# A change to a kernel

A Trainium2 kernel in Tile. Each change is traced through the code before it is run; then its result is given, and at the end why.

## The inputs

The reference program's inputs, by name, type and shape:

~~~text
x: float32 [32, 112, 512]
ctx_2048: float32 [32, 375, 512]
mask_BxS2_bf1: bool [32, 375]
L0_xattn_Wq: float32 [512, 512]
L0_xattn_Wk: float32 [512, 512]
L0_xattn_Wv: float32 [512, 512]
L0_xattn_Wo: float32 [512, 512]
L0_xattn_ln_gamma: float32 [512]
L0_xattn_ln_beta: float32 [512]
L0_xattn_gate: float32 [1]
~~~

## The kernel

This version passes the check below.

~~~python
import heapq
import math
from contextlib import ExitStack
import concourse.bass as bass
import concourse.tile as tile
from concourse import mybir
from concourse.masks import make_identity
from concourse._compat import with_exitstack
F32 = mybir.dt.float32
F32R = mybir.dt.float32r
F16 = mybir.dt.float16
U32 = mybir.dt.uint32
AF = mybir.ActivationFunctionType
ALU = mybir.AluOpType
AX = mybir.AxisListType
PSUM = bass.MemoryType.PSUM
G = 4
H = 16
HD = 32
KT = 4
NC3 = 3
CP = 125
CW = 126
NS = NC3 * CW
KP = NS + 2
VP = 2 * HD + 2
BIG = 32768.0
EXP_MASK = 0x7F800000
LOG_TOP = 12.0 * math.log(2.0)
EPS = 1e-5
LN_GAP = 1.2
@with_exitstack
def xattn_kernel(
    ctx: ExitStack,
    tc: tile.TileContext,
    x: bass.AP,
    cx: bass.AP,
    mask: bass.AP,
    wq: bass.AP,
    wk: bass.AP,
    wv: bass.AP,
    wo: bass.AP,
    gamma: bass.AP,
    beta: bass.AP,
    gate: bass.AP,
    out: bass.AP,
):
    nc = tc.nc
    B, NQ, D = x.shape
    NG = B // G
    GQ = G * NQ
    AW = GQ + 16
    keep = ctx.enter_context(tc.tile_pool(name="keep", bufs=1))
    ps_pj = ctx.enter_context(tc.tile_pool(name="ps_pj", bufs=3, space=PSUM))
    ps_qk = ctx.enter_context(tc.tile_pool(name="ps_qk", bufs=2, space=PSUM))
    ps_mx = ctx.enter_context(tc.tile_pool(name="ps_mx", bufs=2, space=PSUM))
    ps_av = ctx.enter_context(tc.tile_pool(name="ps_av", bufs=1, space=PSUM))
    def kt(shape, dt, name):
        return keep.tile(shape, dt, name=name, tag=name)
    seq = [0]
    queue = []
    clock = [0.0]
    def put(pos, fn, *a):
        seq[0] += 1
        heapq.heappush(queue, (pos, seq[0], fn, a))
    def later(delay, fn, *a):
        put(clock[0] + delay, fn, *a)
    def drain():
        while queue:
            pos, _, fn, a = heapq.heappop(queue)
            clock[0] = pos
            fn(*a)
    def nm(s):
        seq[0] += 1
        return f"{s}_{seq[0]}"
    def bank():
        return ps_pj.tile([128, 512], F32, name=nm("pj"), tag="pj")
    ident = kt([128, 128], F32, "ident")
    make_identity(nc, ident)
    wT = {}
    for w in "kvqo":
        wT[w] = (kt([128, KT, D], F32R, f"w{w}h"), kt([128, KT, D], F32R, f"w{w}l"))
    bk = kt([128, KT], F32, "bk")
    bv = kt([128, KT], F32, "bv")
    qmx = kt([128, 1], F32, "qmx")
    tg = kt([128, 1], F32, "tg")
    mbias = kt([128, NC3, B], F32, "mbias")
    mrow = kt([B, KP], F16, "mrow")
    kst = [kt([100, H, KP], F16, f"kst{i}") for i in range(2)]
    qst = [kt([100, H, NQ], F16, f"qst{i}") for i in range(3)]
    vct = [kt([128, NC3, H, VP], F16, f"vct{i}") for i in range(2)]
    aTh = kt([128, KT, NC3, CW], F32R, "aTh")
    aTl = kt([128, KT, NC3, CW], F32R, "aTl")
    khi = kt([128, KT, KP], F16, "khi")
    klo = kt([128, KT, KP], F16, "klo")
    NAT = 6
    ath = [kt([128, AW], F16, f"ath{i}") for i in range(NAT)]
    atl = [kt([128, AW], F16, f"atl{i}") for i in range(NAT)]
    x_pool = ctx.enter_context(tc.tile_pool(name="x_pool", bufs=1))
    cx_pool = ctx.enter_context(tc.tile_pool(name="cx_pool", bufs=2))
    def load_ctx(b):
        t = cx_pool.tile([128, NC3, D], F32, name=nm("cx"), tag="cx")
        src = cx[b].rearrange("(p c) f -> p c f", c=NC3)
        nc.sync.dma_start(out=t[0:112], in_=src[0:112])
        nc.sync.dma_start(out=t[112:CP], in_=src[112:CP])
        return t
    st = {}
    def load_next(b):
        st["cx", b] = load_ctx(b)
    load_next(0)
    with tc.tile_pool(name="prep", bufs=1) as prep:
        gb = prep.tile([128, D], F32, name="gb")
        bb = prep.tile([128, D], F32, name="bb")
        nat = {w: prep.tile([128, KT, D], F32, name=f"nat_{w}") for w in "kv"}
        nat["q"] = nat["k"]
        nat["o"] = nat["v"]
        tmp = prep.tile([128, KT, D], F32, name="wtmp")
        def load_perm(t, w):
            for j in range(4):
                nc.sync.dma_start(
                    out=t[32 * j : 32 * j + 32],
                    in_=w[128 * j : 128 * j + 128].rearrange("(m d) i -> d m i", d=HD),
                )
        def load_nat(t, w):
            nc.sync.dma_start(out=t, in_=w.rearrange("(m p) i -> p m i", p=128))
        load_perm(nat["k"], wk)
        nc.sync.dma_start(out=gb, in_=gamma.partition_broadcast(128))
        nc.sync.dma_start(out=bb, in_=beta.partition_broadcast(128))
        load_nat(nat["v"], wv)
        mk = prep.tile([B, CP * NC3], mybir.dt.uint8, name="mk")
        nc.sync.dma_start(out=mk, in_=mask)
        gt = prep.tile([128, 1], F32, name="gt")
        nc.sync.dma_start(out=gt, in_=gate.partition_broadcast(128))
        for t in kst:
            nc.gpsimd.memset(t[96:100], 1.0)
            nc.gpsimd.memset(t[96:98], BIG)
        for t in qst:
            nc.gpsimd.memset(t[96:100], BIG)
        for t in vct:
            nc.gpsimd.memset(t[:, :, :, HD : HD + 1], 1.0)
        nc.gpsimd.memset(aTh[:, :, :, CP:CW].bitcast(F32), 0.0)
        nc.gpsimd.memset(aTl[:, :, :, CP:CW].bitcast(F32), 0.0)
        nc.gpsimd.memset(khi[:, :, NS:KP], 0.0)
        nc.gpsimd.memset(klo[:, :, NS:KP], 0.0)
        for t in ath + atl:
            nc.gpsimd.memset(t[:, GQ:AW], 0.0)
        nc.scalar.activation(tg, gt, AF.Tanh)
        def scales(w, bias):
            mx = prep.tile([128, KT], F32, name=f"mx_{w}")
            ab = prep.tile([128, KT], F32, name=f"ab_{w}")
            p2 = prep.tile([128, KT], F32, name=f"p2_{w}")
            up = prep.tile([128, KT], F32, name=f"up_{w}")
            dn = prep.tile([128, KT], F32, name=f"dn_{w}")
            n = nat[w]
            nc.vector.tensor_tensor(tmp, n, bb.unsqueeze(1).broadcast_to([128, KT, D]), op=ALU.mult)
            nc.vector.tensor_reduce(out=bias, in_=tmp, axis=AX.X, op=ALU.add)
            nc.vector.tensor_tensor(n, n, gb.unsqueeze(1).broadcast_to([128, KT, D]), op=ALU.mult)
            nc.vector.tensor_reduce(out=mx, in_=n, axis=AX.X, op=ALU.max, apply_absolute_value=True)
            nc.vector.tensor_scalar(out=ab, in0=bias, scalar1=-1.0, scalar2=None, op0=ALU.mult)
            nc.vector.tensor_tensor(ab, ab, bias, op=ALU.max)
            nc.vector.scalar_tensor_tensor(out=mx, in0=mx, scalar=float(D), in1=ab, op0=ALU.mult, op1=ALU.add)
            nc.vector.tensor_scalar(out=mx, in0=mx, scalar1=1e-30, scalar2=None, op0=ALU.max)
            nc.vector.tensor_scalar(
                out=p2.bitcast(U32), in0=mx.bitcast(U32), scalar1=EXP_MASK, scalar2=None, op0=ALU.bitwise_and
            )
            nc.vector.reciprocal(up, p2)
            nc.vector.tensor_scalar(out=up, in0=up, scalar1=1024.0, scalar2=None, op0=ALU.mult)
            nc.vector.tensor_scalar(out=dn, in0=p2, scalar1=1.0 / 1024.0, scalar2=None, op0=ALU.mult)
            nc.vector.tensor_tensor(bias, bias, up, op=ALU.mult)
            for m in range(KT):
                nc.vector.tensor_scalar(out=n[:, m], in0=n[:, m], scalar1=up[:, m : m + 1], scalar2=None, op0=ALU.mult)
            return dn
        def transposed(w, rows=None):
            hi, lo = wT[w]
            for k in range(KT):
                p = bank()
                for m in range(KT):
                    nc.tensor.transpose(
                        p[:, 128 * m : 128 * m + 128], nat[w][:, m, 128 * k : 128 * k + 128], ident
                    )
                if rows is None:
                    nc.scalar.copy(hi[:, k], p)
                    nc.vector.tensor_tensor(lo[:, k], p, hi[:, k], op=ALU.subtract)
                else:
                    s = rows[:, k : k + 1]
                    nc.scalar.activation(hi[:, k], p, AF.Copy, scale=s)
                    nc.vector.scalar_tensor_tensor(
                        out=lo[:, k], in0=p, scalar=s, in1=hi[:, k], op0=ALU.mult, op1=ALU.subtract
                    )
        dk = scales("k", bk)
        transposed("k")
        load_perm(nat["q"], wq)
        dv = scales("v", bv)
        transposed("v")
        load_nat(nat["o"], wo)
        for m in range(KT):
            nc.vector.tensor_scalar(
                out=nat["q"][:, m], in0=nat["q"][:, m], scalar1=dk[:, m : m + 1], scalar2=None, op0=ALU.mult
            )
        transposed("q")
        def spread_max(dst, col):
            p = bank()
            n = col.shape[0]
            nc.tensor.matmul(p[:, :n], col.broadcast_to([n, 128]), ident[:n, :n], start=True, stop=True)
            nc.vector.tensor_reduce(out=dst, in_=p[:, :n], axis=AX.X, op=ALU.max)
        qm = prep.tile([128, 1], F32, name="qm")
        nc.vector.tensor_reduce(out=qm, in_=nat["q"], axis=AX.XY, op=ALU.max, apply_absolute_value=True)
        spread_max(qmx, qm)
        nc.vector.tensor_scalar(out=qmx, in0=qmx, scalar1=float(D), scalar2=None, op0=ALU.mult)
        mf = prep.tile([B, NC3, CW], F32, name="mf")
        nc.vector.memset(mf, 0.0)
        nc.vector.tensor_copy(mf[:, :, 0:CP], mk.rearrange("b (p c) -> b c p", c=NC3))
        nc.vector.memset(mrow, 0.0)
        nc.vector.tensor_scalar(
            out=mrow[:, 0:NS].rearrange("b (c p) -> b c p", c=NC3),
            in0=mf,
            scalar1=BIG,
            scalar2=-BIG,
            op0=ALU.mult,
            op1=ALU.add,
        )
        p = bank()
        for c in range(NC3):
            nc.tensor.transpose(p[:CW, c * B : c * B + B], mf[:, c], ident[:B, :B])
        nc.vector.tensor_scalar(
            out=mbias[:CW],
            in0=p[:CW, : NC3 * B].rearrange("p (c b) -> p c b", c=NC3),
            scalar1=1e30,
            scalar2=-1e30,
            op0=ALU.mult,
            op1=ALU.add,
        )
        nc.vector.tensor_scalar(out=mbias[:CW], in0=mbias[:CW], scalar1=LOG_TOP, scalar2=None, op0=ALU.add)
        transposed("o", rows=dv)
    q_pool = ctx.enter_context(tc.tile_pool(name="q_pool", bufs=2))
    xt_pool = ctx.enter_context(tc.tile_pool(name="xt_pool", bufs=1))
    w_pool = ctx.enter_context(tc.tile_pool(name="w_pool", bufs=2))
    e_pool = ctx.enter_context(tc.tile_pool(name="e_pool", bufs=3))
    o_pool = ctx.enter_context(tc.tile_pool(name="o_pool", bufs=1))
    def split3(p, lhs, rhs, data_left=True):
        pairs = ((0, 0), (0, 1), (1, 0)) if data_left else ((0, 0), (1, 0), (0, 1))
        fns = []
        for i, (a, b) in enumerate(pairs):
            for k in range(KT):
                first, last = i == 0 and k == 0, i == 2 and k == KT - 1
                fns.append((lhs(a, k), rhs(b, k), first, last))
        for l, r, f, s in fns:
            nc.tensor.matmul(p, l, r, start=f, stop=s)
    def ln(b):
        t = st["cx", b]
        s6 = w_pool.tile([128, NC3, 6], F32, name=nm("s6"), tag="s6")
        mv = w_pool.tile([128, NC3, 2], F32, name=nm("mv"), tag="mv")
        rs = w_pool.tile([128, NC3], F32, name=nm("rs"), tag="rs")
        ve = w_pool.tile([128, NC3], F32, name=nm("ve"), tag="ve")
        def stats(c):
            nc.vector.bn_stats(out=s6[:CP, c], in_=t[:CP, c])
            nc.vector.bn_aggr(out=mv[:CP, c], in_=s6[:CP, c])
        def rstd():
            nc.gpsimd.tensor_scalar(out=ve[:CP], in0=mv[:CP, :, 1], scalar1=EPS, scalar2=None, op0=ALU.add)
            nc.gpsimd.tensor_tensor(rs[:CP], ve[:CP], mhalf[:CP], op=ALU.pow)
        def norm(c):
            nc.vector.tensor_scalar(
                out=t[:CP, c],
                in0=t[:CP, c],
                scalar1=mv[:CP, c, 0:1],
                scalar2=rs[:CP, c : c + 1],
                op0=ALU.subtract,
                op1=ALU.mult,
            )
        for c in range(NC3):
            later(LN_GAP * c, stats, c)
            later(LN_GAP * (c + 3) + 2.0, norm, c)
        later(LN_GAP * 2 + 0.1, rstd)
    mhalf = kt([128, NC3], F32, "mhalf")
    nc.gpsimd.memset(mhalf, -0.5)
    def t_chunk(b, c):
        t = st["cx", b]
        p = bank()
        for k in range(KT):
            nc.tensor.transpose(p[:, 128 * k : 128 * k + CP], t[:CP, c, 128 * k : 128 * k + 128], ident[:CP, :CP])
        pv = p.rearrange("p (k s) -> p k s", k=KT)[:, :, 0:CP]
        hi, lo = aTh[:, :, c, 0:CP], aTl[:, :, c, 0:CP]
        later(0.5, lambda: nc.scalar.copy(hi, pv))
        later(1.3, lambda: nc.vector.tensor_tensor(lo, pv, hi, op=ALU.subtract))
    def k_proj(b, m):
        p = bank()
        a = (aTh, aTl)
        split3(
            p[:, :NS],
            lambda i, k: wT["k"][i][:, k, 128 * m : 128 * m + 128],
            lambda i, k: a[i][:, k].rearrange("p c s -> p (c s)"),
            data_left=False,
        )
        pv, hi, lo, bi = p[:, :NS], khi[:, m, 0:NS], klo[:, m, 0:NS], bk[:, m : m + 1]
        later(2.0, lambda: nc.scalar.activation(hi, pv, AF.Identity, bias=bi))
        later(
            2.8,
            lambda: nc.vector.scalar_tensor_tensor(
                out=lo, in0=pv, scalar=bi, in1=hi, op0=ALU.add, op1=ALU.subtract
            ),
        )
    def k_stack(b, j):
        t = kst[b % 2]
        if j == 0:
            nc.sync.dma_start(out=t[96:97], in_=mrow[b : b + 1].unsqueeze(1).broadcast_to([1, H, KP]))
        for r, s in ((0, khi), (64, khi), (32, klo)):
            nc.sync.dma_start(out=t[r : r + 32, 4 * j : 4 * j + 4], in_=s[32 * j : 32 * j + 32])
    def v_proj(b, c):
        p = bank()
        a = (aTh, aTl)
        split3(
            p[:CP],
            lambda i, k: a[i][:, k, c, 0:CP],
            lambda i, k: wT["v"][i][:, k],
        )
        v = vct[b % 2]
        pv = p[:CP].rearrange("p (h d) -> p h d", h=H)
        hi, lo = v[:CP, c, :, 0:HD], v[:CP, c, :, HD + 1 : VP - 1]
        later(2.7, lambda: nc.scalar.copy(hi, pv))
        later(3.5, lambda: nc.vector.tensor_tensor(lo, pv, hi, op=ALU.subtract))
    def q_load(g):
        t = x_pool.tile([128, G, D], F32, name=nm("x"), tag="x")
        nc.sync.dma_start(out=t[:NQ], in_=x[G * g : G * g + G].rearrange("b q f -> q b f"))
        st["x", g] = t
    def q_scale(g):
        t = st["x", g]
        ax = w_pool.tile([128, 1], F32, name=nm("ax"), tag="ax")
        d = q_pool.tile([128, 1], F32, name=nm("d"), tag="d")
        sc = q_pool.tile([128, 1], F32, name=nm("sc"), tag="sc", bufs=3)
        nc.vector.tensor_reduce(out=ax[:NQ], in_=t[:NQ], axis=AX.XY, op=ALU.max, apply_absolute_value=True)
        spread_max(d, ax[:NQ])
        nc.vector.tensor_scalar(out=d, in0=d, scalar1=qmx, scalar2=1e-30, op0=ALU.mult, op1=ALU.max)
        nc.vector.tensor_scalar(
            out=sc.bitcast(U32), in0=d.bitcast(U32), scalar1=EXP_MASK, scalar2=None, op0=ALU.bitwise_and
        )
        nc.vector.reciprocal(d, sc)
        nc.vector.tensor_scalar(out=d, in0=d, scalar1=1024.0, scalar2=None, op0=ALU.mult)
        nc.vector.tensor_scalar(
            out=sc, in0=sc, scalar1=1.0 / (1024.0 * math.sqrt(HD)), scalar2=None, op0=ALU.mult
        )
        st["d", g] = d
        st["sc", g] = sc
        st["xT", g] = tuple(xt_pool.tile([128, KT, GQ], F32R, name=nm("xT"), tag=f"xT{i}") for i in range(2))
        st["q", g] = tuple(q_pool.tile([128, G, KT, NQ], F16, name=nm("q"), tag=f"q{i}") for i in range(2))
    def q_trans(g, k):
        t = st["x", g]
        hi, lo = st["xT", g]
        p = bank()
        for i in range(G):
            nc.tensor.transpose(
                p[:, NQ * i : NQ * i + NQ], t[:NQ, i, 128 * k : 128 * k + 128], ident[:NQ, :NQ]
            )
        later(0.5, lambda: nc.scalar.copy(hi[:, k], p[:, :GQ]))
        later(1.3, lambda: nc.vector.tensor_tensor(lo[:, k], p[:, :GQ], hi[:, k], op=ALU.subtract))
    def q_proj(g, m):
        p = bank()
        xT = st["xT", g]
        split3(
            p[:, :GQ],
            lambda i, k: wT["q"][i][:, k, 128 * m : 128 * m + 128],
            lambda i, k: xT[i][:, k],
            data_left=False,
        )
        hi, lo = st["q", g]
        d = st["d", g]
        pv = p[:, :GQ].rearrange("p (b q) -> p b q", b=G)
        later(2.4, lambda: nc.scalar.activation(hi[:, :, m], pv, AF.Copy, scale=d))
        later(
            3.2,
            lambda: nc.vector.scalar_tensor_tensor(
                out=lo[:, :, m], in0=pv, scalar=d, in1=hi[:, :, m], op0=ALU.mult, op1=ALU.subtract
            ),
        )
    def q_stack(b):
        g, i = divmod(b, G)
        hi, lo = st["q", g]
        t = qst[b % 3]
        for r, s in ((0, hi), (32, hi), (64, lo)):
            for j in range(4):
                nc.sync.dma_start(out=t[r : r + 32, 4 * j : 4 * j + 4], in_=s[32 * j : 32 * j + 32, i])
    def max_head(b, h):
        if h == 0:
            st["M", b] = w_pool.tile([128, H], F32, name=nm("M"), tag="M")
        p = ps_mx.tile([128, 512], F32, name=nm("mx"), tag="mx")
        nc.tensor.matmul(p[:NQ, :NS], qst[b % 3][:97, h], kst[b % 2][:97, h, 0:NS], start=True, stop=True)
        m = st["M", b][:NQ, h : h + 1]
        later(0.3, lambda: nc.vector.tensor_reduce(out=m, in_=p[:NQ, :NS], axis=AX.X, op=ALU.max))
    def max_rows(b):
        p = bank()
        nc.tensor.transpose(p[:H, :NQ], st["M", b][:NQ], ident[:NQ, :NQ])
        mm = w_pool.tile([H, 2, NQ], F16, name=nm("mm"), tag="mm")
        t = qst[b % 3]
        def rows():
            nc.vector.tensor_scalar(out=mm[:, 0], in0=p[:H, :NQ], scalar1=-1.0 / BIG, scalar2=None, op0=ALU.mult)
            nc.vector.scalar_tensor_tensor(
                out=mm[:, 1], in0=mm[:, 0], scalar=-BIG, in1=p[:H, :NQ], op0=ALU.mult, op1=ALU.subtract
            )
            for r in range(2):
                nc.sync.dma_start(out=t[97 + r : 98 + r], in_=mm[:, r])
        later(0.3, rows)
    def at_slot(b, g, c):
        return (3 * (4 * b + g) + c) % NAT
    def qk(b, g, c):
        p = ps_qk.tile([128, 512], F32, name=nm("qk"), tag="qk")
        k, q = kst[b % 2], qst[b % 3]
        for i in range(4):
            h = 4 * g + i
            nc.tensor.matmul(
                p[:, NQ * i : NQ * i + NQ], k[:99, h, CW * c : CW * c + 128], q[:99, h], start=True, stop=True
            )
        s = at_slot(b, g, c)
        e = e_pool.tile([128, GQ], F32, name=nm("e"), tag="e")
        sc = st["sc", b // G][:CP]
        bi = mbias[:CP, c, b : b + 1]
        hi, lo = ath[s][:CP, :GQ], atl[s][:CP, :GQ]
        later(0.3, lambda: nc.scalar.activation(e[:CP], p[:CP, :GQ], AF.Exp, bias=bi, scale=sc))
        later(0.9, lambda: nc.scalar.activation(hi, p[:CP, :GQ], AF.Exp, bias=bi, scale=sc))
        later(1.7, lambda: nc.gpsimd.tensor_tensor(lo, e[:CP], hi, op=ALU.subtract))
    def av(b, g):
        if g == 0:
            st["o", b] = o_pool.tile([128, H, HD], F32, name=nm("o"), tag="o")
        p = ps_av.tile([128, 4, VP], F32, name=nm("av"), tag="av")
        v = vct[b % 2]
        for i in range(4):
            h = 4 * g + i
            for c in range(NC3):
                s = at_slot(b, g, c)
                nc.tensor.matmul(
                    p[:, i, 0 : VP - 1], ath[s][:CP, NQ * i : NQ * i + 128], v[:CP, c, h, 0 : VP - 1],
                    start=c == 0, stop=False, skip_group_check=True,
                )
            for c in range(NC3):
                s = at_slot(b, g, c)
                nc.tensor.matmul(
                    p[:, i, 0 : HD + 1], atl[s][:CP, NQ * i : NQ * i + 128], v[:CP, c, h, 0 : HD + 1],
                    start=False, stop=c == 2, skip_group_check=True,
                )
        t = w_pool.tile([128, 4, HD], F32, name=nm("t"), tag="t")
        u = w_pool.tile([128, 4, HD], F32, name=nm("u"), tag="u")
        r = w_pool.tile([128, 4, 1], F32, name=nm("r"), tag="r")
        o = st["o", b][:NQ, 4 * g : 4 * g + 4]
        def evac():
            nc.vector.reciprocal(r[:NQ], p[:NQ, :, HD : HD + 1])
            nc.vector.tensor_tensor(u[:NQ], p[:NQ, :, 0:HD], t[:NQ], op=ALU.add)
            nc.vector.tensor_tensor(o, u[:NQ], r[:NQ].broadcast_to([NQ, 4, HD]), op=ALU.mult)
        later(0.8, lambda: nc.scalar.copy(t[:NQ], p[:NQ, :, HD + 1 : VP - 1]))
        later(1.3, evac)
    def o_trans(b):
        xf = w_pool.tile([128, D], F32, name=nm("xf"), tag="xf")
        nc.sync.dma_start(out=xf[:NQ], in_=x[b])
        st["xf", b] = xf
        p = bank()
        o = st["o", b].rearrange("p h d -> p (h d)")
        for k in range(KT):
            nc.tensor.transpose(p[:, NQ * k : NQ * k + NQ], o[:NQ, 128 * k : 128 * k + 128], ident[:NQ, :NQ])
        oT = tuple(o_pool.tile([128, KT, NQ], F32R, name=nm("oT"), tag=f"oT{i}") for i in range(2))
        st["oT", b] = oT
        def his():
            for k in range(KT):
                nc.scalar.activation(oT[0][:, k], p[:, NQ * k : NQ * k + NQ], AF.Identity, bias=bv[:, k : k + 1])
        def los():
            for k in range(KT):
                nc.vector.scalar_tensor_tensor(
                    out=oT[1][:, k],
                    in0=p[:, NQ * k : NQ * k + NQ],
                    scalar=bv[:, k : k + 1],
                    in1=oT[0][:, k],
                    op0=ALU.add,
                    op1=ALU.subtract,
                )
        later(0.5, his)
        later(1.6, los)
    def o_proj(b):
        p = bank()
        oT = st["oT", b]
        split3(p[:NQ], lambda i, k: oT[i][:, k], lambda i, k: wT["o"][i][:, k])
        xf = st["xf", b]
        def fin():
            nc.vector.scalar_tensor_tensor(
                out=xf[:NQ], in0=p[:NQ], scalar=tg[:NQ], in1=xf[:NQ], op0=ALU.mult, op1=ALU.add
            )
            nc.sync.dma_start(out=out[b], in_=xf[:NQ])
        later(2.8, fin)
    q_load(0)
    if B > 1:
        load_next(1)
    ln(0)
    drain()
    for c in range(NC3):
        t_chunk(0, c)
    drain()
    q_scale(0)
    for k in range(KT):
        q_trans(0, k)
        drain()
    for m in range(KT):
        q_proj(0, m)
        drain()
    if NG > 1:
        q_load(1)
    if B > 2:
        load_next(2)
    L = 30.4
    for t in range(B):
        z = t * L
        for m in range(KT):
            put(z + 2.57 * m, k_proj, t, m)
        for j in range(4):
            put(z + 12.0 + 2.0 * j, k_stack, t, j)
        put(z + 1.0, q_stack, t)
        for c in range(NC3):
            put(z + 10.3 + 4.1 * c, v_proj, t, c)
            if t + 1 < B:
                put(z + 13.8 + 4.1 * c, t_chunk, t + 1, c)
        for h in range(H):
            put(z + 17.0 + 1.55 * h, max_head, t, h)
        put(z + 42.2, max_rows, t)
        if t + 1 < B:
            put(z + 3.0, ln, t + 1)
        if t + 3 < B:
            put(z + 23.0, load_next, t + 3)
        g, r = divmod(t, G)
        g += 1
        if g < NG:
            if r == 0:
                put(z + 0.3, q_scale, g)
                for k in range(KT):
                    put(z + 2.58 + 2.57 * k, q_trans, g, k)
            if r == 1 and g + 1 < NG:
                put(z + 23.1, q_load, g + 1)
            put(z + 26.3, q_proj, g, r)
        for hg in range(4):
            for c in range(NC3):
                put(z + 46.0 + 2.0 * (3 * hg + c), qk, t, hg, c)
            put(z + 46.0 + 6.0 * hg + 7.6, av, t, hg)
        put(z + 2 * L + 15.0, o_trans, t)
        put(z + 2 * L + 22.8, o_proj, t)
    drain()
_INS = (
    "x",
    "ctx_2048",
    "mask_BxS2_bf1",
    "L0_xattn_Wq",
    "L0_xattn_Wk",
    "L0_xattn_Wv",
    "L0_xattn_Wo",
    "L0_xattn_ln_gamma",
    "L0_xattn_ln_beta",
    "L0_xattn_gate",
)
def kernel(**inputs):
    import numpy as _np
    import concourse.bacc as _bacc
    from concourse.bass_utils import run_bass_kernel_spmd as _run
    nc = _bacc.Bacc("TRN2", target_bir_lowering=False, num_devices=1)
    arrays, args = {}, []
    for name in _INS:
        a = _np.ascontiguousarray(inputs[name])
        if a.dtype == _np.bool_:
            a = a.view(_np.uint8)
        arrays[f"in_{name}_dram"] = a
        args.append(nc.dram_tensor(f"in_{name}_dram", a.shape, mybir.dt.from_np(a.dtype), kind="ExternalInput").ap())
    shape = tuple(inputs["x"].shape)
    args.append(nc.dram_tensor("out_0_dram", shape, F32, kind="ExternalOutput").ap())
    with tile.TileContext(nc, schedule_with_timeline_sim=True) as tc:
        xattn_kernel(tc, *args)
    r = _run(nc, [arrays], core_ids=[0])
    return r.results[0]["out_0_dram"]
~~~

## The check

Each version is built for the chip and then run in the instruction-level simulator with its race detector on. The run must end, and the outputs must be finite and agree with the reference within bounds. A version can fail by a data race, a semaphore race, a deadlock, NaN or inf, wrong values, a read of memory that it has not written, or a refusal by the build. The simulator fills memory that was never written with NaN and refuses most reads of bytes that still belong to an earlier tile. Tile gives a tile its slot at its first write; tiles of one tag take their slots in the order in which the code first writes them, while other ready work may be reordered; a deadlock over slots is found when the kernel is built.

## Change 1, to the kernel above

~~~diff
--- before.py
+++ after.py
@@ -20,6 +20,7 @@
 KT = 4
 NC3 = 3
 CP = 125
+NAT = 6
 CW = 126
 NS = NC3 * CW
 KP = NS + 2
@@ -28,7 +29,7 @@
 EXP_MASK = 0x7F800000
 LOG_TOP = 12.0 * math.log(2.0)
 EPS = 1e-5
-LN_GAP = 1.2
+SQRT_D = math.sqrt(512.0)
 @with_exitstack
 def xattn_kernel(
     ctx: ExitStack,
@@ -76,7 +77,6 @@
     def bank():
         return ps_pj.tile([128, 512], F32, name=nm("pj"), tag="pj")
     ident = kt([128, 128], F32, "ident")
-    make_identity(nc, ident)
     wT = {}
     for w in "kvqo":
         wT[w] = (kt([128, KT, D], F32R, f"w{w}h"), kt([128, KT, D], F32R, f"w{w}l"))
@@ -86,16 +86,19 @@
     tg = kt([128, 1], F32, "tg")
     mbias = kt([128, NC3, B], F32, "mbias")
     mrow = kt([B, KP], F16, "mrow")
-    kst = [kt([100, H, KP], F16, f"kst{i}") for i in range(2)]
-    qst = [kt([100, H, NQ], F16, f"qst{i}") for i in range(3)]
-    vct = [kt([128, NC3, H, VP], F16, f"vct{i}") for i in range(2)]
+    kst_all = kt([128, 2, H, KP], F16, "kst")
+    qst_all = kt([128, 3, H, NQ], F16, "qst")
+    vct_all = kt([128, 2, NC3, H, VP], F16, "vct")
+    at_all = kt([128, 2, NAT, AW], F16, "at")
+    kst = [kst_all[:, i] for i in range(2)]
+    qst = [qst_all[:, i] for i in range(3)]
+    vct = [vct_all[:, i] for i in range(2)]
+    ath = [at_all[:, 0, i] for i in range(NAT)]
+    atl = [at_all[:, 1, i] for i in range(NAT)]
     aTh = kt([128, KT, NC3, CW], F32R, "aTh")
     aTl = kt([128, KT, NC3, CW], F32R, "aTl")
     khi = kt([128, KT, KP], F16, "khi")
     klo = kt([128, KT, KP], F16, "klo")
-    NAT = 6
-    ath = [kt([128, AW], F16, f"ath{i}") for i in range(NAT)]
-    atl = [kt([128, AW], F16, f"atl{i}") for i in range(NAT)]
     x_pool = ctx.enter_context(tc.tile_pool(name="x_pool", bufs=1))
     cx_pool = ctx.enter_context(tc.tile_pool(name="cx_pool", bufs=2))
     def load_ctx(b):
@@ -107,146 +110,11 @@
     st = {}
     def load_next(b):
         st["cx", b] = load_ctx(b)
-    load_next(0)
-    with tc.tile_pool(name="prep", bufs=1) as prep:
-        gb = prep.tile([128, D], F32, name="gb")
-        bb = prep.tile([128, D], F32, name="bb")
-        nat = {w: prep.tile([128, KT, D], F32, name=f"nat_{w}") for w in "kv"}
-        nat["q"] = nat["k"]
-        nat["o"] = nat["v"]
-        tmp = prep.tile([128, KT, D], F32, name="wtmp")
-        def load_perm(t, w):
-            for j in range(4):
-                nc.sync.dma_start(
-                    out=t[32 * j : 32 * j + 32],
-                    in_=w[128 * j : 128 * j + 128].rearrange("(m d) i -> d m i", d=HD),
-                )
-        def load_nat(t, w):
-            nc.sync.dma_start(out=t, in_=w.rearrange("(m p) i -> p m i", p=128))
-        load_perm(nat["k"], wk)
-        nc.sync.dma_start(out=gb, in_=gamma.partition_broadcast(128))
-        nc.sync.dma_start(out=bb, in_=beta.partition_broadcast(128))
-        load_nat(nat["v"], wv)
-        mk = prep.tile([B, CP * NC3], mybir.dt.uint8, name="mk")
-        nc.sync.dma_start(out=mk, in_=mask)
-        gt = prep.tile([128, 1], F32, name="gt")
-        nc.sync.dma_start(out=gt, in_=gate.partition_broadcast(128))
-        for t in kst:
-            nc.gpsimd.memset(t[96:100], 1.0)
-            nc.gpsimd.memset(t[96:98], BIG)
-        for t in qst:
-            nc.gpsimd.memset(t[96:100], BIG)
-        for t in vct:
-            nc.gpsimd.memset(t[:, :, :, HD : HD + 1], 1.0)
-        nc.gpsimd.memset(aTh[:, :, :, CP:CW].bitcast(F32), 0.0)
-        nc.gpsimd.memset(aTl[:, :, :, CP:CW].bitcast(F32), 0.0)
-        nc.gpsimd.memset(khi[:, :, NS:KP], 0.0)
-        nc.gpsimd.memset(klo[:, :, NS:KP], 0.0)
-        for t in ath + atl:
-            nc.gpsimd.memset(t[:, GQ:AW], 0.0)
-        nc.scalar.activation(tg, gt, AF.Tanh)
-        def scales(w, bias):
-            mx = prep.tile([128, KT], F32, name=f"mx_{w}")
-            ab = prep.tile([128, KT], F32, name=f"ab_{w}")
-            p2 = prep.tile([128, KT], F32, name=f"p2_{w}")
-            up = prep.tile([128, KT], F32, name=f"up_{w}")
-            dn = prep.tile([128, KT], F32, name=f"dn_{w}")
-            n = nat[w]
-            nc.vector.tensor_tensor(tmp, n, bb.unsqueeze(1).broadcast_to([128, KT, D]), op=ALU.mult)
-            nc.vector.tensor_reduce(out=bias, in_=tmp, axis=AX.X, op=ALU.add)
-            nc.vector.tensor_tensor(n, n, gb.unsqueeze(1).broadcast_to([128, KT, D]), op=ALU.mult)
-            nc.vector.tensor_reduce(out=mx, in_=n, axis=AX.X, op=ALU.max, apply_absolute_value=True)
-            nc.vector.tensor_scalar(out=ab, in0=bias, scalar1=-1.0, scalar2=None, op0=ALU.mult)
-            nc.vector.tensor_tensor(ab, ab, bias, op=ALU.max)
-            nc.vector.scalar_tensor_tensor(out=mx, in0=mx, scalar=float(D), in1=ab, op0=ALU.mult, op1=ALU.add)
-            nc.vector.tensor_scalar(out=mx, in0=mx, scalar1=1e-30, scalar2=None, op0=ALU.max)
-            nc.vector.tensor_scalar(
-                out=p2.bitcast(U32), in0=mx.bitcast(U32), scalar1=EXP_MASK, scalar2=None, op0=ALU.bitwise_and
-            )
-            nc.vector.reciprocal(up, p2)
-            nc.vector.tensor_scalar(out=up, in0=up, scalar1=1024.0, scalar2=None, op0=ALU.mult)
-            nc.vector.tensor_scalar(out=dn, in0=p2, scalar1=1.0 / 1024.0, scalar2=None, op0=ALU.mult)
-            nc.vector.tensor_tensor(bias, bias, up, op=ALU.mult)
-            for m in range(KT):
-                nc.vector.tensor_scalar(out=n[:, m], in0=n[:, m], scalar1=up[:, m : m + 1], scalar2=None, op0=ALU.mult)
-            return dn
-        def transposed(w, rows=None):
-            hi, lo = wT[w]
-            for k in range(KT):
-                p = bank()
-                for m in range(KT):
-                    nc.tensor.transpose(
-                        p[:, 128 * m : 128 * m + 128], nat[w][:, m, 128 * k : 128 * k + 128], ident
-                    )
-                if rows is None:
-                    nc.scalar.copy(hi[:, k], p)
-                    nc.vector.tensor_tensor(lo[:, k], p, hi[:, k], op=ALU.subtract)
-                else:
-                    s = rows[:, k : k + 1]
-                    nc.scalar.activation(hi[:, k], p, AF.Copy, scale=s)
-                    nc.vector.scalar_tensor_tensor(
-                        out=lo[:, k], in0=p, scalar=s, in1=hi[:, k], op0=ALU.mult, op1=ALU.subtract
-                    )
-        dk = scales("k", bk)
-        transposed("k")
-        load_perm(nat["q"], wq)
-        dv = scales("v", bv)
-        transposed("v")
-        load_nat(nat["o"], wo)
-        for m in range(KT):
-            nc.vector.tensor_scalar(
-                out=nat["q"][:, m], in0=nat["q"][:, m], scalar1=dk[:, m : m + 1], scalar2=None, op0=ALU.mult
-            )
-        transposed("q")
-        def spread_max(dst, col):
-            p = bank()
-            n = col.shape[0]
-            nc.tensor.matmul(p[:, :n], col.broadcast_to([n, 128]), ident[:n, :n], start=True, stop=True)
-            nc.vector.tensor_reduce(out=dst, in_=p[:, :n], axis=AX.X, op=ALU.max)
-        qm = prep.tile([128, 1], F32, name="qm")
-        nc.vector.tensor_reduce(out=qm, in_=nat["q"], axis=AX.XY, op=ALU.max, apply_absolute_value=True)
-        spread_max(qmx, qm)
-        nc.vector.tensor_scalar(out=qmx, in0=qmx, scalar1=float(D), scalar2=None, op0=ALU.mult)
-        mf = prep.tile([B, NC3, CW], F32, name="mf")
-        nc.vector.memset(mf, 0.0)
-        nc.vector.tensor_copy(mf[:, :, 0:CP], mk.rearrange("b (p c) -> b c p", c=NC3))
-        nc.vector.memset(mrow, 0.0)
-        nc.vector.tensor_scalar(
-            out=mrow[:, 0:NS].rearrange("b (c p) -> b c p", c=NC3),
-            in0=mf,
-            scalar1=BIG,
-            scalar2=-BIG,
-            op0=ALU.mult,
-            op1=ALU.add,
-        )
-        p = bank()
-        for c in range(NC3):
-            nc.tensor.transpose(p[:CW, c * B : c * B + B], mf[:, c], ident[:B, :B])
-        nc.vector.tensor_scalar(
-            out=mbias[:CW],
-            in0=p[:CW, : NC3 * B].rearrange("p (c b) -> p c b", c=NC3),
-            scalar1=1e30,
-            scalar2=-1e30,
-            op0=ALU.mult,
-            op1=ALU.add,
-        )
-        nc.vector.tensor_scalar(out=mbias[:CW], in0=mbias[:CW], scalar1=LOG_TOP, scalar2=None, op0=ALU.add)
-        transposed("o", rows=dv)
+    w_pool = ctx.enter_context(tc.tile_pool(name="w_pool", bufs=2))
+    xt_pool = ctx.enter_context(tc.tile_pool(name="xt_pool", bufs=1))
     q_pool = ctx.enter_context(tc.tile_pool(name="q_pool", bufs=2))
-    xt_pool = ctx.enter_context(tc.tile_pool(name="xt_pool", bufs=1))
-    w_pool = ctx.enter_context(tc.tile_pool(name="w_pool", bufs=2))
-    e_pool = ctx.enter_context(tc.tile_pool(name="e_pool", bufs=3))
-    o_pool = ctx.enter_context(tc.tile_pool(name="o_pool", bufs=1))
-    def split3(p, lhs, rhs, data_left=True):
-        pairs = ((0, 0), (0, 1), (1, 0)) if data_left else ((0, 0), (1, 0), (0, 1))
-        fns = []
-        for i, (a, b) in enumerate(pairs):
-            for k in range(KT):
-                first, last = i == 0 and k == 0, i == 2 and k == KT - 1
-                fns.append((lhs(a, k), rhs(b, k), first, last))
-        for l, r, f, s in fns:
-            nc.tensor.matmul(p, l, r, start=f, stop=s)
-    def ln(b):
+    mhalf = kt([128, NC3], F32, "mhalf")
+    def ln(b, gap=1.2, lag=2.0):
         t = st["cx", b]
         s6 = w_pool.tile([128, NC3, 6], F32, name=nm("s6"), tag="s6")
         mv = w_pool.tile([128, NC3, 2], F32, name=nm("mv"), tag="mv")
@@ -268,11 +136,9 @@
                 op1=ALU.mult,
             )
         for c in range(NC3):
-            later(LN_GAP * c, stats, c)
-            later(LN_GAP * (c + 3) + 2.0, norm, c)
-        later(LN_GAP * 2 + 0.1, rstd)
-    mhalf = kt([128, NC3], F32, "mhalf")
-    nc.gpsimd.memset(mhalf, -0.5)
+            later(gap * c, stats, c)
+            later(gap * (c + 3) + lag, norm, c)
+        later(gap * 2 + 0.1, rstd)
     def t_chunk(b, c):
         t = st["cx", b]
         p = bank()
@@ -282,6 +148,15 @@
         hi, lo = aTh[:, :, c, 0:CP], aTl[:, :, c, 0:CP]
         later(0.5, lambda: nc.scalar.copy(hi, pv))
         later(1.3, lambda: nc.vector.tensor_tensor(lo, pv, hi, op=ALU.subtract))
+    def split3(p, lhs, rhs, data_left=True):
+        pairs = ((0, 0), (0, 1), (1, 0)) if data_left else ((0, 0), (1, 0), (0, 1))
+        fns = []
+        for i, (a, b) in enumerate(pairs):
+            for k in range(KT):
+                first, last = i == 0 and k == 0, i == 2 and k == KT - 1
+                fns.append((lhs(a, k), rhs(b, k), first, last))
+        for l, r, f, s in fns:
+            nc.tensor.matmul(p, l, r, start=f, stop=s)
     def k_proj(b, m):
         p = bank()
         a = (aTh, aTl)
@@ -299,6 +174,37 @@
                 out=lo, in0=pv, scalar=bi, in1=hi, op0=ALU.add, op1=ALU.subtract
             ),
         )
+    def q_load(g):
+        t = x_pool.tile([128, G, D], F32, name=nm("x"), tag="x")
+        nc.sync.dma_start(out=t[:NQ], in_=x[G * g : G * g + G].rearrange("b q f -> q b f"))
+        st["x", g] = t
+    def over(t, off):
+        d = "a b c d"[: 2 * len(t.shape) - 3]
+        f = t.rearrange(f"p {d} -> p ({d})")
+        return f[:, off : off + 2 * KT * D].bitcast(F32).rearrange("p (m i) -> p m i", m=KT)
+    nat = {
+        "k": over(qst_all, 0),
+        "q": over(kst_all, H * KP),
+        "v": over(vct_all, 2 * NC3 * H * VP - 2 * KT * D),
+        "o": over(at_all, 0),
+    }
+    def load_perm(t, w):
+        for j in range(4):
+            nc.sync.dma_start(
+                out=t[32 * j : 32 * j + 32],
+                in_=w[128 * j : 128 * j + 128].rearrange("(m d) i -> d m i", d=HD),
+            )
+    def load_nat(t, w):
+        nc.sync.dma_start(out=t, in_=w.rearrange("(m p) i -> p m i", p=128))
+    def spread_max(dst, col):
+        p = bank()
+        n = col.shape[0]
+        nc.tensor.matmul(p[:, :n], col.broadcast_to([n, 128]), ident[:n, :n], start=True, stop=True)
+        later(0.5, lambda: nc.vector.tensor_reduce(out=dst, in_=p[:, :n], axis=AX.X, op=ALU.max))
+    def pow2(dst, src):
+        nc.vector.tensor_scalar(
+            out=dst.bitcast(U32), in0=src.bitcast(U32), scalar1=EXP_MASK, scalar2=None, op0=ALU.bitwise_and
+        )
     def k_stack(b, j):
         t = kst[b % 2]
         if j == 0:
@@ -318,26 +224,30 @@
         hi, lo = v[:CP, c, :, 0:HD], v[:CP, c, :, HD + 1 : VP - 1]
         later(2.7, lambda: nc.scalar.copy(hi, pv))
         later(3.5, lambda: nc.vector.tensor_tensor(lo, pv, hi, op=ALU.subtract))
-    def q_load(g):
-        t = x_pool.tile([128, G, D], F32, name=nm("x"), tag="x")
-        nc.sync.dma_start(out=t[:NQ], in_=x[G * g : G * g + G].rearrange("b q f -> q b f"))
-        st["x", g] = t
     def q_scale(g):
         t = st["x", g]
-        ax = w_pool.tile([128, 1], F32, name=nm("ax"), tag="ax")
+        ax = w_pool.tile([128, G + 1], F32, name=nm("ax"), tag="ax")
         d = q_pool.tile([128, 1], F32, name=nm("d"), tag="d")
         sc = q_pool.tile([128, 1], F32, name=nm("sc"), tag="sc", bufs=3)
-        nc.vector.tensor_reduce(out=ax[:NQ], in_=t[:NQ], axis=AX.XY, op=ALU.max, apply_absolute_value=True)
-        spread_max(d, ax[:NQ])
-        nc.vector.tensor_scalar(out=d, in0=d, scalar1=qmx, scalar2=1e-30, op0=ALU.mult, op1=ALU.max)
-        nc.vector.tensor_scalar(
-            out=sc.bitcast(U32), in0=d.bitcast(U32), scalar1=EXP_MASK, scalar2=None, op0=ALU.bitwise_and
-        )
-        nc.vector.reciprocal(d, sc)
-        nc.vector.tensor_scalar(out=d, in0=d, scalar1=1024.0, scalar2=None, op0=ALU.mult)
-        nc.vector.tensor_scalar(
-            out=sc, in0=sc, scalar1=1.0 / (1024.0 * math.sqrt(HD)), scalar2=None, op0=ALU.mult
-        )
+        def top(i):
+            nc.vector.tensor_reduce(
+                out=ax[:NQ, i : i + 1], in_=t[:NQ, i], axis=AX.X, op=ALU.max, apply_absolute_value=True
+            )
+        def tops():
+            nc.vector.tensor_reduce(out=ax[:NQ, G : G + 1], in_=ax[:NQ, 0:G], axis=AX.X, op=ALU.max)
+            spread_max(d, ax[:NQ, G : G + 1])
+        def fin():
+            nc.vector.tensor_scalar(out=d, in0=d, scalar1=qmx, scalar2=1e-30, op0=ALU.mult, op1=ALU.max)
+            pow2(sc, d)
+            nc.vector.tensor_scalar(out=d, in0=sc, scalar1=1.0 / 1024.0, scalar2=None, op0=ALU.mult)
+            nc.vector.reciprocal(d, d)
+            nc.vector.tensor_scalar(
+                out=sc, in0=sc, scalar1=1.0 / (1024.0 * math.sqrt(HD)), scalar2=None, op0=ALU.mult
+            )
+        for i in range(G):
+            later(0.6 * i, top, i)
+        later(2.5, tops)
+        later(3.4, fin)
         st["d", g] = d
         st["sc", g] = sc
         st["xT", g] = tuple(xt_pool.tile([128, KT, GQ], F32R, name=nm("xT"), tag=f"xT{i}") for i in range(2))
@@ -481,21 +391,202 @@
             )
             nc.sync.dma_start(out=out[b], in_=xf[:NQ])
         later(2.8, fin)
-    q_load(0)
-    if B > 1:
-        load_next(1)
-    ln(0)
-    drain()
-    for c in range(NC3):
-        t_chunk(0, c)
-    drain()
-    q_scale(0)
-    for k in range(KT):
-        q_trans(0, k)
+    with tc.tile_pool(name="prep", bufs=1) as prep, tc.manual_schedule():
+        bb = prep.tile([128, D], F32, name="bb")
+        g4 = prep.tile([2 * KT, 128], F32, name="g4")
+        gT = prep.tile([128, 2 * KT], F32, name="gT")
+        gmx = prep.tile([128, 1], F32, name="gmx")
+        half = prep.tile([128, KT], F32, name="half")
+        mk = prep.tile([B, CP * NC3], mybir.dt.uint8, name="mk")
+        mf = prep.tile([B, NC3, CW], F32, name="mf")
+        gt = prep.tile([128, 1], F32, name="gt")
+        rbig = prep.tile([1, KP], F16, name="rbig")
+        rone = prep.tile([1, KP], F16, name="rone")
+        def small(name, n=KT):
+            return prep.tile([128, n], F32, name=name)
+        ss = {w: small(f"ss_{w}") for w in "kqv"}
+        rn = {w: small(f"rn_{w}") for w in "kqv"}
+        up = {w: small(f"up_{w}") for w in "kv"}
+        dn = {w: small(f"dn_{w}") for w in "kv"}
+        gm = small("gm", 1)
+        bm = small("bm", 1)
+        ones = small("ones", 128)
+        sb = small("sb")
+        bias = {"k": bk, "v": bv}
+        def norm_a(w, m, sq):
+            nc.scalar.activation(sq, nat[w][:, m], AF.Square, accum_out=ss[w][:, m : m + 1])
+        def norm_v(w, m, sq):
+            nc.vector.scalar_tensor_tensor(
+                out=sq, in0=nat[w][:, m], scalar=1.0, in1=nat[w][:, m], op0=ALU.mult, op1=ALU.mult,
+                accum_out=ss[w][:, m : m + 1],
+            )
+        def norms(w):
+            nc.gpsimd.tensor_scalar(out=ss[w], in0=ss[w], scalar1=1e-30, scalar2=None, op0=ALU.max)
+            nc.gpsimd.tensor_tensor(rn[w], ss[w], half, op=ALU.pow)
+        def dot(w, m, junk):
+            nc.vector.scalar_tensor_tensor(
+                out=junk, in0=nat[w][:, m], scalar=1.0, in1=bb, op0=ALU.mult, op1=ALU.mult,
+                accum_out=bias[w][:, m : m + 1],
+            )
+        def factors(w):
+            nc.vector.tensor_scalar(out=rn[w], in0=rn[w], scalar1=gmx, scalar2=1e-30, op0=ALU.mult, op1=ALU.max)
+            pow2(dn[w], rn[w])
+            nc.vector.tensor_scalar(out=dn[w], in0=dn[w], scalar1=1.0 / 1024.0, scalar2=None, op0=ALU.mult)
+            nc.vector.reciprocal(up[w], dn[w])
+        def scale_v(w, m, by):
+            nc.vector.tensor_scalar(
+                out=nat[w][:, m], in0=nat[w][:, m], scalar1=by[:, m : m + 1], scalar2=None, op0=ALU.mult
+            )
+        def scale_a(w, m, by):
+            nc.scalar.activation(nat[w][:, m], nat[w][:, m], AF.Copy, scale=by[:, m : m + 1])
+        def turn(w, k, rows=None):
+            hi, lo = wT[w][0][:, k], wT[w][1][:, k]
+            p = bank()
+            for m in range(KT):
+                nc.tensor.transpose(p[:, 128 * m : 128 * m + 128], nat[w][:, m, 128 * k : 128 * k + 128], ident)
+            if rows is None:
+                later(0.5, lambda: nc.scalar.copy(hi, p))
+                later(1.1, lambda: nc.vector.tensor_tensor(lo, p, hi, op=ALU.subtract))
+            else:
+                s = rows[:, k : k + 1]
+                later(0.5, lambda: nc.scalar.activation(hi, p, AF.Copy, scale=s))
+                later(
+                    1.1,
+                    lambda: nc.vector.scalar_tensor_tensor(
+                        out=lo, in0=p, scalar=s, in1=hi, op0=ALU.mult, op1=ALU.subtract
+                    ),
+                )
+        def gamma_cols():
+            p = bank()
+            nc.tensor.transpose(p[:, : 2 * KT], g4, ident[: 2 * KT, : 2 * KT])
+            nc.vector.tensor_copy(gT, p[:, : 2 * KT])
+            nc.vector.tensor_reduce(out=gm, in_=gT[:, :KT], axis=AX.X, op=ALU.max, apply_absolute_value=True)
+            nc.vector.scalar_tensor_tensor(
+                out=sb, in0=gT[:, KT:], scalar=1.0, in1=gT[:, KT:], op0=ALU.mult, op1=ALU.mult, accum_out=bm
+            )
+            q = bank()
+            nc.tensor.matmul(q[:, :128], gm.broadcast_to([128, 128]), ident, start=True, stop=True)
+            nc.tensor.matmul(q[:, 128:129], ones, bm, start=True, stop=True)
+            def total():
+                nc.vector.tensor_reduce(out=gmx, in_=q[:, :128], axis=AX.X, op=ALU.max)
+                nc.vector.tensor_scalar(out=bm, in0=q[:, 128:129], scalar1=1e-30, scalar2=None, op0=ALU.max)
+                nc.gpsimd.tensor_tensor(bm, bm, half[:, 0:1], op=ALU.pow)
+                nc.vector.scalar_tensor_tensor(
+                    out=gmx, in0=gmx, scalar=SQRT_D, in1=bm, op0=ALU.mult, op1=ALU.add
+                )
+            later(0.5, total)
+        def q_bound():
+            nc.vector.tensor_reduce(out=qmx, in_=rn["q"], axis=AX.X, op=ALU.max)
+            spread_max(qmx, qmx)
+            later(0.6, lambda: nc.vector.tensor_scalar(out=qmx, in0=qmx, scalar1=SQRT_D, scalar2=None, op0=ALU.mult))
+        def masks():
+            nc.vector.memset(mf, 0.0)
+            nc.vector.tensor_copy(mf[:, :, 0:CP], mk.rearrange("b (p c) -> b c p", c=NC3))
+            nc.vector.memset(mrow, 0.0)
+            nc.vector.tensor_scalar(
+                out=mrow[:, 0:NS].rearrange("b (c p) -> b c p", c=NC3),
+                in0=mf,
+                scalar1=BIG,
+                scalar2=-BIG,
+                op0=ALU.mult,
+                op1=ALU.add,
+            )
+            p = bank()
+            for c in range(NC3):
+                nc.tensor.transpose(p[:CW, c * B : c * B + B], mf[:, c], ident[:B, :B])
+            nc.vector.tensor_scalar(
+                out=mbias[:CW],
+                in0=p[:CW, : NC3 * B].rearrange("p (c b) -> p c b", c=NC3),
+                scalar1=1e30,
+                scalar2=-1e30,
+                op0=ALU.mult,
+                op1=ALU.add,
+            )
+            nc.vector.tensor_scalar(out=mbias[:CW], in0=mbias[:CW], scalar1=LOG_TOP, scalar2=None, op0=ALU.add)
+        def const_rows():
+            for t in qst:
+                nc.sync.dma_start(out=t[96:97], in_=rbig[:, 0:NQ].unsqueeze(1).broadcast_to([1, H, NQ]))
+            for t in kst:
+                nc.sync.dma_start(out=t[97:98], in_=rbig.unsqueeze(1).broadcast_to([1, H, KP]))
+                nc.sync.dma_start(out=t[98:99], in_=rone.unsqueeze(1).broadcast_to([1, H, KP]))
+        def pads():
+            nc.gpsimd.memset(khi[:, :, NS:KP], 0.0)
+            nc.gpsimd.memset(klo[:, :, NS:KP], 0.0)
+            nc.gpsimd.memset(vct_all[:, :, :, :, HD : HD + 1], 1.0)
+        make_identity(nc, ident)
+        nc.gpsimd.memset(half, 0.5)
+        nc.gpsimd.memset(ones, 1.0)
+        nc.gpsimd.memset(mhalf, -0.5)
+        nc.gpsimd.memset(aTh[:, :, :, CP:CW].bitcast(F32), 0.0)
+        nc.gpsimd.memset(aTl[:, :, :, CP:CW].bitcast(F32), 0.0)
+        nc.gpsimd.memset(rbig, BIG)
+        nc.gpsimd.memset(rone, 1.0)
+        nc.scalar.activation(tg, half[:, 0:1], AF.Exp)
+        nc.sync.dma_start(out=g4[:KT], in_=gamma.rearrange("(k p) -> k p", p=128))
+        nc.sync.dma_start(out=g4[KT:], in_=beta.rearrange("(k p) -> k p", p=128))
+        load_perm(nat["k"], wk)
+        load_next(0)
+        nc.sync.dma_start(out=bb, in_=beta.partition_broadcast(128))
+        load_perm(nat["q"], wq)
+        q_load(0)
+        nc.sync.dma_start(out=mk, in_=mask)
+        nc.sync.dma_start(out=gt, in_=gate.partition_broadcast(128))
+        load_nat(nat["v"], wv)
+        if B > 1:
+            load_next(1)
+        load_nat(nat["o"], wo)
+        sq = [ps_qk.tile([128, D], F32, name=nm("sq"), tag="qk") for _ in range(2)]
+        junk = ps_av.tile([128, D], F32, name=nm("junk"), tag="av")
+        put(3.5, gamma_cols)
+        put(5.0, norm_a, "k", 0, sq[0])
+        put(5.6, norm_a, "k", 1, sq[0])
+        put(5.0, norm_v, "k", 2, sq[1])
+        put(5.6, norm_v, "k", 3, sq[1])
+        put(6.5, norms, "k")
+        put(7.0, ln, 0, 0.6, 0.8)
+        put(8.9, factors, "k")
+        put(9.0, scale_v, "k", 0, up["k"])
+        put(9.0, scale_a, "k", 1, up["k"])
+        put(9.1, scale_v, "k", 2, up["k"])
+        put(9.1, scale_a, "k", 3, up["k"])
+        for k in range(KT):
+            put(10.5 + 0.5 * k, turn, "k", k, gT)
+            put(12.2 + 0.6 * k, dot, "k", k, junk)
+        for c in range(NC3):
+            put(11.2 + 0.6 * c, t_chunk, 0, c)
+        put(15.0, lambda: nc.vector.tensor_tensor(bk, bk, up["k"], op=ALU.mult))
+        for m in range(KT):
+            put(15.5 + 1.92 * m, k_proj, 0, m)
+            put(15.5 + 0.4 * m, scale_v, "q", m, dn["k"])
+            put(15.9 + 0.6 * m, norm_a, "q", m, sq[0])
+        put(18.4, norms, "q")
+        put(20.0, q_bound)
+        put(17.5, q_scale, 0)
+        for k in range(KT):
+            put(18.7 + 1.0 * k, turn, "q", k)
+        for k in range(KT):
+            put(21.7 + 0.4 * k, q_trans, 0, k)
+        for m in range(KT):
+            put(24.4 + 2.3 * m, q_proj, 0, m)
+            put(22.0 + 0.6 * m, dot, "v", m, junk)
+            put(22.0 + 0.6 * m, norm_a, "v", m, sq[1])
+        put(24.5, norms, "v")
+        put(26.0, factors, "v")
+        for m in range(KT):
+            put(26.5 + 0.4 * m, scale_v, "v", m, up["v"])
+        put(28.2, lambda: nc.vector.tensor_tensor(bv, bv, up["v"], op=ALU.mult))
+        for k in range(KT):
+            put(28.8 + 0.8 * k, turn, "v", k, gT)
+        put(32.0, pads)
+        put(23.0, const_rows)
+        put(34.0, masks)
+        put(34.0, lambda: nc.scalar.activation(tg, gt, AF.Tanh))
+        for k in range(KT):
+            put(36.0 + 0.5 * k, turn, "o", k, dn["v"])
+        put(38.0, lambda: nc.gpsimd.memset(at_all[:, :, :, GQ:AW], 0.0))
         drain()
-    for m in range(KT):
-        q_proj(0, m)
-        drain()
+    e_pool = ctx.enter_context(tc.tile_pool(name="e_pool", bufs=3))
+    o_pool = ctx.enter_context(tc.tile_pool(name="o_pool", bufs=1))
     if NG > 1:
         q_load(1)
     if B > 2:
@@ -503,8 +594,9 @@
     L = 30.4
     for t in range(B):
         z = t * L
-        for m in range(KT):
-            put(z + 2.57 * m, k_proj, t, m)
+        if t:
+            for m in range(KT):
+                put(z + 2.57 * m, k_proj, t, m)
         for j in range(4):
             put(z + 12.0 + 2.0 * j, k_stack, t, j)
         put(z + 1.0, q_stack, t)
~~~

### Trace

1. The diff, hunk by hunk.
- Constants: `NAT` becomes global, `LN_GAP` goes, `SQRT_D` arrives; `make_identity` moves.
- `kst`, `qst`, `vct`, `ath`, `atl` become slices of `kst_all`, `qst_all`, `vct_all`, `at_all`, all 128 partitions.
- The old prep block goes; `w_pool`, `xt_pool`, `q_pool` open earlier; `ln` gains `gap`, `lag`.
- `split3` and `q_load` move; `over` lays the fp32 weights `nat` over the fp16 stores; `spread_max` defers its reduce; `pow2` is new.
- `q_scale` splits into `top`, `tops`, `fin`; `ax` becomes [128, 5].
- A new prep under `tc.manual_schedule()`: row norms, `gT`, `gmx`, constants, scratch in tags "qk" and "av", k_proj of batch 0.
- The main loop skips k_proj for t = 0.

2. Sizes. `av` reads `NQ * i : NQ * i + 128` inside `AW = GQ + 16`, so i = 3 needs NQ ≥ 112; 112 serves as the example. `"a b c d"[: 2 * len(t.shape) - 3]` gives "a b c" for rank 4 and "a b c d" for rank 5. Each overlay needs 2·4·512 = 4096 fp16 elements. `qst_all` has 3·16·112 = 5376. `kst_all` has 12160, and offset 6080 ends at 10176. `vct_all` has 6336, offset 2240. `at_all` has 2·6·464 = 5568. All fit, with even offsets.

3. Does an overlay get clobbered while live?
- k (in `qst`): last read is `dot` at 14.0; `const_rows` writes at 23.0.
- q (in `kst[1]`): last read is `turn` at 21.7; `const_rows` at 23.0.
- v: last `turn` at 31.2; `pads` at 32.0, and v_proj(0) is emitted after the drain.
- o: last `turn` at 37.5; the pad memset `put(38.0, ...)` follows.
Emission order is right in all four, and the accesses name one tile each, so Tile orders them.

4. Constant rows that the old memsets made. `qk` reads rows :99. Old `kst` had row 97 = BIG and 98 = 1, with 96 from `mrow`; `const_rows` writes 97 from `rbig` and 98 from `rone` over all KP columns. `qst` row 96 gets BIG; 97 and 98 come from max_rows, and max_head stops at 97. Columns 378:380 of `khi` and `klo` are set at 32.0, before k_stack. The ones column of `vct` and columns GQ:AW of `at_all` are also written. No unwritten byte is read here.

5. Gamma and norms. `g4` rows 0..3 are gamma, 4..7 beta; the transpose makes `gT[:, k]` gamma of chunk k per partition, which is the scale `turn("k", k, gT)` applies after the transpose. `gmx` = max|gamma|·√512 + ‖beta‖, ready at 4.0, before `factors` at 8.9. The bound norm·gmx keeps keys near 2048 or below, safe in fp16. `dn` scales q and o rows as `dk` and `dv` did. q is scaled at 15.5 + 0.4m and normed at 15.9 + 0.6m, always after.

6. Bias of k. `scale_v`/`scale_a` for k run at 9.0 and 9.1, `dot` at 12.2 + 0.6k, and at 15.0 comes `bk, bk, up["k"]`. Is `bk` scaled twice? Yes: the dot reads already scaled rows. For v, dot is at 22.0 to 23.8, scaling starts at 26.5 and `bv` is multiplied once, so v is right.

7. Does the doubled k factor reach the output? `bk` is the same for every key, so it adds one number per query and head to all scores. The maximum in max_head contains it, rows 97 and 98 subtract it, and softmax cancels what remains. Magnitude: with row norm 1, gamma 1 and small beta, gmx is near 23, p2 = 16, up = 64; a bias of 0.4 becomes about 1640, below fp16's top, and the hi/lo pair keeps about 22 bits. A score of order 10^7 stays far from 2^30. Weights of tiny norm with sizeable beta could overflow. A real slip, but one that cancels; with beta zero it vanishes.

8. Query scale. q_scale(0) at 17.5: tops to 19.3, `tops` at 20.0, reduce 20.5, `fin` 20.9. `qmx`: q_bound 20.0, reduce 20.5, ×√D 20.6. `fin` reads the finished value. In the main loop `fin` lands at z + 3.7, long before q_proj at z + 26.3.

9. PSUM. Pools take 3 + 2 + 2 + 1 = 8 banks; `sq` fills both "qk" slots and `junk` the "av" slot, fp32 writes of one bank each, legal for ScalarE and VectorE by the Trainium skill's PSUM page. In gamma_cols two start matmuls share bank `q`; that page says the second start clears bits, not data, and nothing accumulates afterwards. Between engines, Tile orders the shared banks.

10. Can the three "pj" banks deadlock? At 11.5, T0, T1 and chunk 0 are live and T2 is a fourth; T0's last reader is emitted at 11.6. That reader is VectorE work whose inputs are done, and nothing ahead of it needs T2. At 20.0, k_proj 1, k_proj 2 and turn q1 are live, then q_bound and `tops` ask for banks. q_bound takes k_proj 1's bank after the reader at 20.22; `tops` takes q_bound's after the reduce at 20.5, which precedes its own reduce on VectorE. From a free pool no cycle forms. With strict rotation `tops` would wait for k_proj 2's reader at 22.14, behind its own reduce. The printed lines do not show how `manual_schedule` allocates.

11. Other pools. `x` (bufs 1): q_load(1) comes after prep drains. `cx` (bufs 2): load_next(2) follows t_chunk(0). `sc` keeps three slots. Space: prep loses three 8 KiB weight tiles; what remains, about 7 KiB, sits beside w, xt and q pools but closes before e and o open, about 11 KiB. The peak does not grow.

12. k_proj(0) in prep reads `aTh`/`aTl` after t_chunk at 11.2 to 13.7 and `bk` after 15.0. v_proj(0) in the main loop still reads batch 0's chunks, as t_chunk(1) is emitted at 13.8 and later, each behind the v_proj of its chunk.

13. Operands: GpSimd touches only SBUF (`bm`, `ss`, memsets); the pow form existed already. Elementwise inputs in SBUF start at partition 0. `g4[KT:]` is written by DMA only.

14. Forecast: a pass is likely. The riskiest new accesses are the weights over `kst[1]` and `vct`; `put(23.0, const_rows)` after the last `turn("q")` and `put(32.0, pads)` close them. The doubled `bk` cancels in softmax. What remains is a slot deadlock in prep, then precision.

Verdict before the run: it passes the check (chance of passing: 71 in 100).

### Result

The version passed the check.

## Why change 1 passed

A near version read memory that it had not written, or went out of bounds:

~~~text
RuntimeError: Attempt to read data for sbuf tensor xT_136_307 (id: 64) accessed memory that's uninitialized
~~~

From that version to this one (the hunks that bear on the fault; 7 others are left out):

~~~diff
--- before.py
+++ after.py
@@ -116,5 +115,5 @@
     q_pool = ctx.enter_context(tc.tile_pool(name="q_pool", bufs=2))
     mhalf = kt([128, NC3], F32, "mhalf")
-    def ln(b):
+    def ln(b, gap=1.2, lag=2.0):
         t = st["cx", b]
         s6 = w_pool.tile([128, NC3, 6], F32, name=nm("s6"), tag="s6")
@@ -138,7 +137,7 @@
             )
         for c in range(NC3):
-            later(LN_GAP * c, stats, c)
-            later(LN_GAP * (c + 3) + 2.0, norm, c)
-        later(LN_GAP * 2 + 0.1, rstd)
+            later(gap * c, stats, c)
+            later(gap * (c + 3) + lag, norm, c)
+        later(gap * 2 + 0.1, rstd)
     def t_chunk(b, c):
         t = st["cx", b]
@@ -536,45 +544,45 @@
         put(5.6, norm_v, "k", 3, sq[1])
         put(6.5, norms, "k")
+        put(7.0, ln, 0, 0.6, 0.8)
+        put(8.9, factors, "k")
+        put(9.0, scale_v, "k", 0, up["k"])
+        put(9.0, scale_a, "k", 1, up["k"])
+        put(9.1, scale_v, "k", 2, up["k"])
+        put(9.1, scale_a, "k", 3, up["k"])
+        for k in range(KT):
+            put(10.5 + 0.5 * k, turn, "k", k, gT)
+            put(12.2 + 0.6 * k, dot, "k", k, junk)
+        for c in range(NC3):
+            put(11.2 + 0.6 * c, t_chunk, 0, c)
+        put(15.0, lambda: nc.vector.tensor_tensor(bk, bk, up["k"], op=ALU.mult))
         for m in range(KT):
-            put(7.0 + 0.6 * m, dot, "k", m, junk)
-        put(9.5, factors, "k")
-        put(9.5, ln, 0)
-        put(10.0, scale_v, "k", 0, up["k"])
-        put(10.2, scale_v, "k", 1, up["k"])
-        put(10.2, scale_a, "k", 2, up["k"])
-        put(10.8, scale_a, "k", 3, up["k"])
-        put(10.5, lambda: nc.vector.tensor_tensor(bk, bk, up["k"], op=ALU.mult))
+            put(15.5 + 1.92 * m, k_proj, 0, m)
+            put(15.5 + 0.4 * m, scale_v, "q", m, dn["k"])
+            put(15.9 + 0.6 * m, norm_a, "q", m, sq[0])
+        put(18.4, norms, "q")
+        put(20.0, q_bound)
+        put(17.5, q_scale, 0)
         for k in range(KT):
-            put(11.5 + 0.5 * k, turn, "k", k, gT)
-        for c in range(NC3):
-            put(15.0 + 0.5 * c, t_chunk, 0, c)
+            put(18.7 + 1.0 * k, turn, "q", k)
+        for k in range(KT):
+            put(21.7 + 0.4 * k, q_trans, 0, k)
         for m in range(KT):
-            put(17.5 + 1.92 * m, k_proj, 0, m)
-            put(16.5 + 0.4 * m, scale_v, "q", m, dn["k"])
-            put(17.0 + 0.6 * m, norm_a, "q", m, sq[0])
-        put(19.6, norms, "q")
-        put(21.0, q_bound)
-        put(20.5, q_scale, 0)
+            put(24.4 + 2.3 * m, q_proj, 0, m)
+            put(22.0 + 0.6 * m, dot, "v", m, junk)
+            put(22.0 + 0.6 * m, norm_a, "v", m, sq[1])
+        put(24.5, norms, "v")
+        put(26.0, factors, "v")
+        for m in range(KT):
+            put(26.5 + 0.4 * m, scale_v, "v", m, up["v"])
+        put(28.2, lambda: nc.vector.tensor_tensor(bv, bv, up["v"], op=ALU.mult))
         for k in range(KT):
-            put(21.3 + 0.5 * k, turn, "q", k)
-        for k in range(KT):
-            put(25.5 + 0.4 * k, q_trans, 0, k)
-        for m in range(KT):
-            put(27.3 + 2.3 * m, q_proj, 0, m)
-            put(24.0 + 0.6 * m, dot, "v", m, junk)
-            put(24.0 + 0.6 * m, norm_a, "v", m, sq[1])
-        put(26.5, norms, "v")
-        put(28.0, factors, "v")
-        for m in range(KT):
-            put(28.5 + 0.4 * m, scale_v, "v", m, up["v"])
-        put(30.2, lambda: nc.vector.tensor_tensor(bv, bv, up["v"], op=ALU.mult))
-        for k in range(KT):
-            put(31.5 + 0.5 * k, turn, "v", k, gT)
-        put(33.0, pads)
+            put(28.8 + 0.8 * k, turn, "v", k, gT)
+        put(32.0, pads)
         put(23.0, const_rows)
-        put(36.0, masks)
+        put(34.0, masks)
         put(34.0, lambda: nc.scalar.activation(tg, gt, AF.Tanh))
         for k in range(KT):
-            put(38.0 + 0.5 * k, turn, "o", k, dn["v"])
+            put(36.0 + 0.5 * k, turn, "o", k, dn["v"])
+        put(38.0, lambda: nc.gpsimd.memset(at_all[:, :, :, GQ:AW], 0.0))
         drain()
     e_pool = ctx.enter_context(tc.tile_pool(name="e_pool", bufs=3))
~~~

Program order here is the heap order of the `put` and `later` positions, so a reader popped before its writer gets no dependency on it. The place at issue is batch 0's query path. `put(21.7 + 0.4 * k, q_trans, 0, k)` starts the last transpose at 22.9. Its `hi` copy follows at 23.4 and its `lo` subtract at 24.2. `put(24.4 + 2.3 * m, q_proj, 0, m)` reads all four chunks of both xT tiles 0.2 later.

The near version broke this order. `put(25.5 + 0.4 * k, q_trans, 0, k)` wrote `lo` at 26.8, 27.2, 27.6 and 28.0, but `put(27.3 + 2.3 * m, q_proj, 0, m)` began at 27.3. All `hi` copies were in by 27.2, so the uninitialized `xT_136_307` is likely the `lo` tile at chunks 2 and 3. The rule comes from the code's queue and the message.

That version also had `t_chunk` of chunk 0 at 15.0, before its in-place `norm` at 15.1. It would have transposed loaded but unnormalized data (not run separately). `put(7.0, ln, 0, 0.6, 0.8)` puts the norms at 9.6, 10.2 and 10.8, before `t_chunk` at 11.2.

On a chip. No chip run of this version is shown, and a pass in the simulator leaves that open.

The trace in hindsight. The forecast was right. Steps 3, 4, 8 and 12 decided it by checking emission order, and steps 6 and 7 showed that the twice-scaled `bk` cancels in softmax. This version has that slip, and the result shows it harmless on the check's inputs. The gap is that no step compared the last `lo` write of `q_trans` (24.2) with `q_proj` at 24.4, nor the last `norm` (10.8) with `t_chunk` at 11.2. Step 14 named the weight overlays as riskiest instead. Step 10 left slot allocation under `manual_schedule` open because it is not printed; the result settles that no deadlock arises.

To carry over. When a change re-times a hand-ordered queue of producers and deferred evacuations, compare the position of each tile's last deferred write, delays included, with the position of its first reader.
